# A change to a kernel

A Trainium2 kernel in raw Bass. Each change is traced through the code before it is run; then its result is given, and at the end why.

## The inputs

From the reference program:

~~~python
kernel_name = 'mk_gnn_resnorm_d2_gnn_r8_118ed0'
~~~

The reference program's inputs, by name, type and shape:

~~~text
x: float32 [6250, 256]
src: int32 [106250]
dst: int32 [106250]
edge_weight: float32 [106250]
edge_weight_n2: float32 [106250]
L0_gnn_gamma: float32 [256]
L0_gnn_beta: float32 [256]
L0_gnn_W_in: float32 [256, 256]
L0_gnn_b_in: float32 [256]
L0_gnn_W_out: float32 [256, 256]
L0_gnn_b_out: float32 [256]
L0_gnn_W_x2i: float32 [512, 512]
L0_gnn_b_x2i: float32 [512]
L0_gnn_W_h2h: float32 [256, 512]
L1_gnn_weight: float32 [256, 256]
L1_gnn_bias: float32 [256]
~~~

## The kernel

This version passes the check below. Parts that the changes do not touch are left out, as marked.

~~~python
import concourse.bass as bass
import concourse.mybir as mybir
from contextlib import ExitStack
P = 128
N, D, E = 6250, 256, 106250
NT = -(-N // P)
NTP = NT + 1
FULL = N // P
TAIL = N - FULL * P
CPG = 4
GE = CPG * P
NG = -(-(E // GE + NT) // 8) * 8
NG_PLAIN = -(-(-(-E // GE)) // 8) * 8
NC = NG * CPG
UR = 256
# ... lines 16 to 18 left out
MW = 260
# ... lines 20 to 34 left out
    def __init__(self, engine, semaphore, base=0):
        self.engine, self.semaphore, self.base, self.n = engine, semaphore, base, 0
# ... lines 37 to 45 left out
def over_tiles(engine, step, after=0, lag=1, turn=2):
    peeled = -(-lag // turn)
    for t in range(turn * peeled):
        step(t, t % turn)
    with engine.Fori(peeled, FULL // turn) as i:
        for s in range(turn):
            step(turn * i + s, s)
    for t in range(FULL, FULL + 1 + after):
        step(t, t % turn)
def gnn_program(nc, x, src, dst, edge_weight, edge_weight_n2, gamma, beta, w_in, b_in, w_out, b_out,
                w_x2i, b_x2i, w_h2h, w_l1, b_l1, out):
    ctx = ExitStack()
    with ctx:
        def sb(name, shape, dt=F32):
            return ctx.enter_context(nc.sbuf_tensor(name, shape, dt))
        def dram(name, shape, dt=F32):
            return nc.dram_tensor(name, shape, dt, kind="Internal").ap()
        class Semaphores(dict):
            def __missing__(self, name):
                self[name] = ctx.enter_context(nc.semaphore(name))
                return self[name]
        S = Semaphores()
# ... lines 68 to 76 left out
        work = sb("work", [P, max(6 * NC + 4096, RING * CPG * MW + 4 * GE + RING * 4 * MW)])
# ... lines 78 to 88 left out
        def part_c(k, n=1):
            return flat_c[:, k * NC:(k + n) * NC]
        raw_si, raw_di = area(0, [NC], I32), area(NC, [NC], I32)
        raw_place = area(0, [NC])
        raw = [area((2 + k) * NC, [NC]) for k in range(4)]
        win, mask, scan, rank, half_win, half_unit, upper_half, win_b = (part_c(k) for k in range(8))
        mask_i, scan_i = mask.bitcast(I32), scan.bitcast(I32)
        rec = part_c(8, 4).rearrange("p (c k) -> p c k", k=4)
        reload = part_c(8, 4).rearrange("p (h q k) -> p h q k", h=2, k=4)
        rec_put = sb("rec_put", [P, RING, 4])
        columns = sb("columns", [P, 4 * D + 7 * NC])
        wio = columns[:, 0:4 * D].rearrange("p (k n) -> p k n", k=2)
        slot_f, src_f, place = (columns[:, 4 * D + k * NC:4 * D + (k + 1) * NC] for k in range(3))
        slot, src_id = slot_f.bitcast(I32), src_f.bitcast(I32)
        carried = columns[:, 4 * D + 3 * NC:4 * D + 7 * NC].rearrange("p (c k) -> p c k", k=RW)
        back = columns[:, 0:4 * NU].rearrange("p (c k) -> p c k", k=2)
        wx = sb("wx", [P, 4, 2 * D])
        wh = sb("wh", [P, 2, 2 * D])
        back_id = wh[:, :, :].rearrange("p k n -> p (k n)").bitcast(I32)[:, 0:2 * NU]
        w1 = sb("w1", [P, 2, D])
        gamma_b, beta_b, b1_b = sb("gamma_b", [P, D]), sb("beta_b", [P, D]), sb("b1_b", [P, D])
        bias_b = sb("bias_b", [P, 4 * D])
        bio_b, bx_b = bias_b[:, 0:2 * D], bias_b[:, 2 * D:4 * D]
        mean_b, scale_b = sb("mean_b", [P, D]), sb("scale_b", [P, D])
        eps_c = sb("eps_c", [P, 1])
        dev = sb("dev", [P, 2])
        ident, ones, upper = sb("ident", [P, P]), sb("ones", [P, P]), sb("upper", [P, P])
        iota = sb("iota", [P, P])
        iota_w = sb("iota_w", [P, NTP])
        iota_u = flat_c[:, 12 * NC:12 * NC + NU]
        pcol = sb("pcol", [P, 1])
        cnt, ends, starts = sb("cnt", [P, NTP]), sb("ends", [P, NTP]), sb("starts", [P, NTP])
        alig, aligi = sb("alig", [P, NTP]), sb("aligi", [P, NTP], I32)
        basew, diag = sb("basew", [P, NTP]), sb("diag", [P, NTP])
        endcol = sb("endcol", [P, 1])
        dlow, dhigh = sb("dlow", [P, 2]), sb("dhigh", [P, 2])
        dlowi, dwini = sb("dlowi", [P, 2], I32), sb("dwini", [P, 2], I32)
        wide, widest = sb("wide", [P, 2]), sb("widest", [P, 1])
        flag = sb("flag", [1, 1], I32)
        low_tab = sb("low_tab", [1, NG], I32)
        low_two = sb("low_two", [1, NG // 2], I32)
        four_wins = sb("four_wins", [1, NU // 4], I32)
        wins_f = sb("wins_f", [1, NU // 4])
        pair_row = sb("pair_row", [1, NU // 2], I32)
        fill_row, flat_row = sb("fill_row", [1, NTP], I32), sb("flat_row", [1, 1], I32)
        zeros = sb("zeros", [P, UR // P, MW])
        stage = sb("stage", [P, RING, CPG], I32)
        bn6, mv, rstd = sb("bn6", [P, 2, 6]), sb("mv", [P, 4, 2]), sb("rstd", [P, 4, 1])
        mv_all, rstd_all = sb("mv_all", [P, NT, 2]), sb("rstd_all", [P, NT])
        big = area(0, [RING, CPG, MW])
        hot_at = RING * CPG * MW
        hot = area(hot_at, [2, CPG, P])
        hot_b = [area(hot_at + 1024 + k * GE, [CPG, P]) for k in range(2)] + [v.rearrange("p (a b) -> p a b", b=P) for v in (bio_b, bx_b)]
        hot_w = area(hot_at + 1024, [2, CPG, P])
        tab = area(hot_at + 2048, [2, D])
        place_b = area(hot_at + 2560, [2, GE])
        extra = hot_at + 3584
        cx, cg, ct = (area(extra + a, [n]) for a, n in ((0, D), (D, 3 * D), (4 * D, D)))
        pair = area(hot_at + 2048, [RING, 4, MW])
        gates_in = columns[:, 8 * D:8 * D + GATES * 4 * D].rearrange("p (k n) -> p k n", k=GATES)
        ub, gb = area(2048, [2, 2 * D]), area(3072, [2, 2 * D])
        st = area(hot_at, [2, 4, P])
        node_rows = area(hot_at + 2048, [2, D])
        result = area(3072, [4, D])
        xn, hn = area(hot_at + 1024, [2, D]), area(hot_at + 1536, [2, D])
        shifted = area(hot_at + 1024, [2, 2 * D])
        mean_t = area(hot_at + 2048, [2, P])
        last_hot = [hot[:, k, :, :] for k in range(2)] + [area(hot_at + 2304 + k * GE, [CPG, P]) for k in range(LAST_HOTS - 2)]
        last_rows = [big[:, k, :, 0:D] for k in range(RING)] + [area(hot_at + 2304 + (LAST_HOTS - 2) * GE, [CPG, D])] + [
            columns[:, 4 * NU + k * CPG * D:4 * NU + (k + 1) * CPG * D].rearrange("p (j d) -> p j d", d=D)
            for k in range(LAST_ROWS - RING - 1)]
        xs, xt = area(6 * NC, [RING, 2 * D]), area(6 * NC + 3904, [D])
        shift_t, bio_t, w_t = area(6 * NC + 2048, [2, P]), area(6 * NC + 2304, [4, P]), area(6 * NC + 2880, [8, P])
        const_row = xs[0:1, 2:4, :]
        in_sums = node_a[:, :, :].rearrange("p t d -> p (t d)").rearrange("p (k n) -> p k n", k=2)
        low_tiles = NTP // 2
        in_w_row = flat_c[0:1, low_tiles * MW:low_tiles * MW + NTP * P]
        in_w = sb("in_w", [P, NT])
        const_b = area(0, [2, 2 * D])
        def hot_flat(h):
# ... lines 169 to 175 stand in the diff
            return v.rearrange("(o n) -> o n", o=1)
        PLAIN, ALL = NG_PLAIN // RING, NG // RING
        PAIRS = NU // 2
        PAIRS_T = PAIRS // (PLAIN - FIRST)
        PACKED = NTP // 2
        LOW_BITS, WIN_BITS = 13, 6
        RANKED = 1 + (PACKED + 1) // 2
        BASES_T = 6
        BACK_TURNS = NU // (2 * RING)
        LAST = BACK_TURNS * RING
        LOADS_W = 11 * 16
        STATS = FULL // 2 + 1
        SUMMED = FULL // (2 * RING)
        SQUARED = SUMMED + 1 + FULL // 4
        SHIFTS = SQUARED + 5
        XPAIRS = FULL // 2
        X_SHIFT = 1 + XPAIRS // RING
        PREP = RANKED + 1
        block = ctx.enter_context(nc.Block())
        @block.sync
        def _(sp):
            sp.wait_ge(S["pads_set"], 1)
            full2 = (E - P * GE) // GE
            for a, to in ((src, raw_si), (dst, raw_di), (edge_weight, raw[2]), (edge_weight_n2, raw[3])):
                v = to.rearrange("p (h q) -> p h q", h=2)
                for s, d in ((a[0:P * GE].rearrange("(g q) -> g q", q=GE), v[:, 0, :]),
                             (a[P * GE:(P + full2) * GE].rearrange("(g q) -> g q", q=GE), v[0:full2, 1, :])):
                    sp.dma_start(d, s).then_inc(S["edges_loaded"], 16)
            sp.wait_ge(S["flagged"], 1)
            general = nc.sync.value_load(flag[0:1, 0:1], min_val=0, max_val=1)
            with sp.If(general):
                sp.wait_ge(S["re_empty"], 1)
                for g in range(NG // 16):
                    sp.dma_start(records[g * 16 * GE:(g + 1) * 16 * GE, :].rearrange("(p q) k -> p (q k)", p=P),
                                 rec[:, 0:16 * GE // P, :].rearrange("p q k -> p (q k)")).then_inc(S["re_cleared"], 16)
                sp.wait_ge(S["re_put"], 16 * NC)
                rv = records.rearrange("(h g q) k -> h g (q k)", h=2, q=GE)
                for hh in range(2):
                    sp.dma_start(reload[:, hh, :, :].rearrange("p q k -> p (q k)"), rv[hh]).then_inc(S["re_loaded"], 16)
            sp.wait_ge(S["lows"], 1)
            sp.dma_start(group_row.rearrange("(h g) -> g h", h=2), dlowi[:, :],
                         allow_slow_non_contiguous=True).then_inc(S["low_tabs"], 16)
            sp.dma_start(place_row.rearrange("(h g q) -> g h q", h=2, q=GE),
                         raw_place.rearrange("p (h q) -> p h q", h=2)).then_inc(S["places_stored"], 16)
            sp.wait_ge(S["low_tabs"], 16)
            sp.dma_start(low_tab[:, :], row_view(group_row)).then_inc(S["low_tabs"], 16)
            sp.wait_ge(S["places_stored"], 16)
            sp.wait_ge(S["low_tabs"], 32)
            sp.sem_inc(S["raw_read"], 1)
            def x_load(q, s):
                sp.dma_start(xs[:, s, :].rearrange("p (t d) -> p t d", t=2),
                             x[2 * q * P:(2 * q + 2) * P, :].rearrange("(t p) d -> p t d", p=P)).then_inc(S[f"xs_loaded{s}"], 16)
            sp.dma_start(xt[0:TAIL, :], x[FULL * P:N, :]).then_inc(S["xt_loaded"], 16)
            for q in range(XPAIRS):
                need(sp, S["x_used"], q - RING + 1)
                x_load(q, q % RING)
            for q in range(XPAIRS):
                need(sp, S["x_used"], XPAIRS - RING + q + 1 if q < RING else 0)
                need(sp, S["x_sq_used"], q - RING + 1)
                x_load(q, q % RING)
            sp.wait_ge(S["rows_ready"], 1)
            for w in range(NTP):
                r = nc.sync.value_load(fill_row[0:1, w:w + 1], min_val=0, max_val=NU * UR)
                sp.dma_start(messages[bass.ds(r, UR), :].rearrange("(p j) c -> p j c", p=P), zeros[:, :, :]).then_inc(S["zero_rows"], 16)
            sp.wait_ge(S["const_made"], 1)
            sp.dma_start(const_rows.rearrange("(o k) n -> o (k n)", o=1), const_row.rearrange("p k n -> p (k n)")).then_inc(S["const_moved"], 16)
            sp.wait_ge(S["const_moved"], 16)
            sp.wait_ge(S["prep_mm"], 4)
            sp.dma_start(cx, x[0:P, :]).then_inc(S["cx_loaded"], 16)
            def out_loads(g, s):
                need(sp, S["out_mm"], g - 1)
                r = nc.sync.value_load(low_tab[0:1, bass.ds(g, 1)], min_val=0, max_val=N - P)
                sp.dma_start(tab[:, s % 2, :], x[bass.ds(r, P), :]).then_inc(S[f"out_load{s % 2}"], 16)
                sp.dma_start(place_b[:, s % 2, :],
                             row_view(place_row[bass.ds(g * GE, GE)]).broadcast_to([P, GE])).then_inc(S[f"out_load{s % 2}"], 16)
            def out_turn(i):
                for s in range(RING):
                    out_loads(RING * i + s, s)
                    if s == 2 and is_tile(i):
                        sp.wait_ge(S["c_h"], i + 1)
# ... lines 256 to 298 left out
            sp.dma_start(const_b.rearrange("p k n -> p (k n)"),
                         const_rows.rearrange("(o k) n -> o (k n)", o=1).broadcast_to([P, 4 * D])).then_inc(S["const_moved"], 16)
# ... lines 301 to 329 left out
        def _(pool):
# ... lines 331 to 337 left out
            nc.gpsimd.memset(zeros[:, :, :], 0.0)
# ... lines 339 to 342 left out
            nc.gpsimd.iota(iota_w[:, :], [[1, NTP]], base=0, channel_multiplier=0,
# ... lines 344 to 346 left out
            with pool.If(general):
                pool.wait_ge(S["re_cleared"], 16 * (NG // 16))
                with pool.Fori(0, NC // RING) as i:
# ... lines 350 to 387 left out
            def x_and_new(t, s):
# ... lines 389 to 393 left out
                nc.gpsimd.tensor_tensor(xn[:, s % 2, :], new, gates_in[:, s % GATES, 3 * D:4 * D], ALU.add).then_inc(S["xn_made"], 1)
                y = tile_of(node_c, t)
                pool.wait_ge(S["hn_made"], t + 1)
                nc.gpsimd.tensor_tensor(y, hn[:, s % 2, :], gb[:, s % 2, 0:D], ALU.mult).then_inc(S["e_m"], 1)
# ... lines 398 to 400 left out
                nc.gpsimd.tensor_tensor(y, y, xn[:, s % 2, :], ALU.add).then_inc(S["e_y"], 1)
# ... lines 402 to 416 left out
        def _(act):
# ... lines 418 to 425 left out
            for d, s in ((wio[:, :, 0:D], w_in.rearrange("(k p) n -> p k n", p=P)),
# ... lines 427 to 430 left out
                         (gamma_b[:, :], row_view(gamma).broadcast_to([P, D])),
                         (beta_b[:, :], row_view(beta).broadcast_to([P, D])),
                         (bio_b[:, 0:D], row_view(b_in).broadcast_to([P, D])),
                         (bio_b[:, D:2 * D], row_view(b_out).broadcast_to([P, D])),
                         (bx_b, row_view(b_x2i).broadcast_to([P, 2 * D])),
                         (b1_b[:, :], row_view(b_l1).broadcast_to([P, D]))):
# ... lines 437 to 520 left out
            def gates_step(t, s):
# ... lines 522 to 531 left out
                if is_tile(t - 3):
# ... lines 533 to 537 left out
                    nc.scalar.activation(in_sums[:, :, bass.ds((t - 3) * P, P)], halves(zeros[:, 0, 0:D]), ACT.Copy).then_inc(S["in_cleared"], 1)
# ... lines 539 to 579 left out
        def _(pe):
# ... lines 581 to 650 left out
            nc.tensor.matmul(ps[7][:, 0:NU], ones[0:NT, :], mask[0:NT, 0:NU], start=True, stop=True).then_inc(S["place_sums"], 1)
# ... lines 652 to 831 left out
        def _(dve):
# ... lines 833 to 844 left out
            def mean_of(to, sums, n=N):
                link(V.tensor_scalar(to[:, :], sums[:, 0:D], 1.0 / n, None, ALU.mult))
                link(V.scalar_tensor_tensor(to[:, :], sums[:, D:2 * D], 1.0 / n, to[:, :], ALU.mult, ALU.add))
# ... lines 848 to 860 left out
            with dve.If(general):
# ... lines 862 to 868 left out
                for n in range(8):
                    k, hh = n // 2, n % 2
                    dve.wait_ge(S["re_turned"], n + 1)
                    o = rec[:, hh * NC // 2:(hh + 1) * NC // 2, k].rearrange("p (g j) -> p g j", j=CPG)
# ... lines 873 to 878 left out
                V.tensor_copy(win, mask_i)
                sub(V.tensor_copy(win_b, scan_i))
                sub(V.tensor_scalar(win_b, win_b, float(NT), None, ALU.is_equal))
                sub(V.tensor_tensor(win, win, win_b, ALU.add))
                sub(V.memset(rank, 0.0))
                with dve.Fori(0, NTP) as w:
                    chain = Chain(dve, S["re_count"], w * 4)
                    chain(V.tensor_scalar(mask, win, iota_w[:, bass.ds(w, 1)], None, ALU.is_equal))
                    chain(V.tensor_tensor_scan(scan, mask, mask, 0.0, ALU.add, ALU.max))
                    V.tensor_copy(cnt[:, bass.ds(w, 1)], scan[:, NC - 1:NC])
                    chain(V.tensor_tensor(mask, scan, mask, ALU.mult))
                    chain(V.tensor_tensor(rank, rank, mask, ALU.add))
# ... lines 891 to 894 left out
                sub(V.tensor_scalar(alig[:, :], aligi[:, :], float(GE), None, ALU.add))
                sub(V.tensor_tensor_scan(ends[:, :], alig[:, :], alig[:, :], 0.0, ALU.add, ALU.max))
                sub(V.tensor_tensor(starts[:, :], ends[:, :], alig[:, :], ALU.subtract))
                sub(V.scalar_tensor_tensor(basew[:, :], starts[:, :], -1.0, ps[6][:, 0:NTP], ALU.add, ALU.add))
                with dve.Fori(0, NTP) as w:
                    chain = Chain(dve, S["re_base"], w * 2)
                    chain(V.tensor_scalar(mask, win, iota_w[:, bass.ds(w, 1)], basew[:, bass.ds(w, 1)], ALU.is_equal, ALU.mult))
                    chain(V.tensor_tensor(rank, rank, mask, ALU.add))
                def hand(i):
# ... lines 904 to 906 left out
                    V.tensor_copy(stage[:, :, 0], rank[:, bass.ds(i * RING, RING)]).then_inc(S["re_handed"], 1)
# ... lines 908 to 910 left out
                with dve.Fori(1, NC // RING) as i:
# ... lines 912 to 936 left out
            for n in range(10):
                k, hh = n // 2, n % 2
                dve.wait_ge(S["columns_turned"], n + 1)
                c = slice(hh * NC // 2, (hh + 1) * NC // 2)
# ... lines 941 to 952 left out
            V.tensor_copy(win, mask_i)
            link(V.tensor_copy(carried[:, :, 2], scan_i))
            V.memset(rank, 0.0)
            link(V.tensor_scalar(upper_half, win, float(PACKED), None, ALU.is_ge))
            link(V.scalar_tensor_tensor(half_win, upper_half, -float(PACKED), win, ALU.mult, ALU.add))
            link(V.tensor_scalar(half_unit, upper_half, 4095.0, 1.0, ALU.mult, ALU.add))
# ... lines 959 to 961 left out
            def x_shift(i, s):
                def run():
                    dve.wait_ge(S[f"xs_loaded{s}"], 16 * (i - X_SHIFT + XPAIRS // RING + 1))
                    mean = mean_b[:, :].rearrange("p (o d) -> p o d", o=1).broadcast_to([P, 2, D])
                    v = xs[:, s, :].rearrange("p (t d) -> p t d", t=2)
                    V.tensor_tensor(v, v, mean, ALU.subtract).then_inc(S["x_shifted"], 1)
                return run
            def x_shift_last():
                dve.wait_ge(S["x_sq_used"], XPAIRS - RING + 1)
                V.tensor_tensor(xs[0:TAIL, 0, 0:D], xt[0:TAIL, :], mean_b[0:TAIL, :], ALU.subtract).then_inc(S["x_shifted"], 1)
            def x_variance():
                dve.wait_ge(S["x_sq_used"], XPAIRS + 1)
                mean_of(scale_b, ps[1])
                dve.sem_inc(S["x_var"], 1)
            def x_affine():
                dve.wait_ge(S["x_var"], 2)
                link(V.reciprocal(scale_b[:, :], scale_b[:, :]))
                dve.wait_ge(S["weights"], LOADS_W)
                link(V.tensor_tensor(scale_b[:, :], scale_b[:, :], gamma_b[:, :], ALU.mult))
                link(V.tensor_tensor(mean_b[:, :], mean_b[:, :], scale_b[:, :], ALU.mult))
                link(V.tensor_tensor(mean_b[:, :], beta_b[:, :], mean_b[:, :], ALU.subtract))
                dve.sem_inc(S["x_var"], 1)
            def keep_affine():
                dve.wait_ge(S["affine_turned"], 1)
                V.tensor_copy(dev[:, :], ps[0][:, 0:D].rearrange("p (k n) -> p k n", k=2)[:, :, 0])
                link(V.tensor_copy(shift_t, halves(ps[0][:, D:2 * D])))
                dve.sem_inc(S["affine_kept"], 1)
            def add_biases():
                dve.wait_ge(S["prep_mm"], 1)
                V.tensor_tensor(bio_b, bio_b, ps[1][:, :], ALU.add)
                V.tensor_tensor(bx_b, bx_b, ps[2][:, :], ALU.add)
                for k in range(2):
                    last = V.tensor_scalar(wh[:, k, :], wh[:, k, :], dev[:, k:k + 1], None, ALU.mult)
                link(last)
                dve.sem_inc(S["biases"], 1)
            def scale_product(c):
                dve.wait_ge(S["prep_mm"], 3 + c)
                for k in range(2):
                    last = V.tensor_scalar(wx[:, 2 * c + k, :], ps[1 + 2 * k][:, :], dev[:, k:k + 1], None, ALU.mult)
                link(last)
                dve.sem_inc(S["w_scaled"], 1)
            def hot_in(g, s):
                need(dve, S["in_mm"], g - 1)
                V.tensor_tensor(hot[:, s % 2, :, :], iota[:, :].rearrange("p (o n) -> p o n", o=1).broadcast_to([P, CPG, P]),
                                place[:, bass.ds(g * CPG, CPG)].rearrange("p (c o) -> p c o", o=1).broadcast_to([P, CPG, P]),
                                ALU.is_equal).then_inc(S["in_hot"], 1)
            def two_lows(i, s):
                v = V.value_load(low_two[0:1, bass.ds(2 * i + s // 2, 1)], min_val=0, max_val=((N - P) << LOW_BITS) + N - P)
                return [(v & ((1 << LOW_BITS) - 1)).with_bounds(min_val=0, max_val=N - P),
                        (v >> LOW_BITS).with_bounds(min_val=0, max_val=N - P)]
            def add_in(g, s, low):
                dve.wait_ge(S["in_mm"], g + 1)
                need(dve, S["in_added"], g)
                o = in_sums[:, :, bass.ds(low, P)]
                V.tensor_tensor(o, o, halves(ps[4 + s % 2][:, 0:D]), ALU.add).then_inc(S["in_added"], 1)
            def in_turn(i, beside=(), first=False, last=False):
                for s in range(RING):
                    g = RING * i + s
                    hot_in(g, s)
                    steps = beside[s::RING]
                    for step in steps[:1]:
                        step()
                    if s == 0 and not first:
                        lows = two_lows(i - 1, 2)
                    elif s % 2:
                        lows = two_lows(i, s - 1)
                    if not (first and s == 0):
                        add_in(g - 1, (s - 1) % RING, lows[(s - 1) % 2])
                        if not (last and s > 0):
                            dve.sem_inc(S["may"], 1)
                            stage_in(g + RING - 1, (s - 1) % RING)
                    for step in steps[1:]:
                        step()
            def in_start(lo):
                dve.sem_inc(S["may"], 1)
                for s in range(RING):
                    stage_in(lo * RING + s, s)
            def in_end(hi):
                add_in(hi * RING - 1, RING - 1, two_lows(hi - 1, 2)[1])
            def rank_steps(k):
                def step(n, do):
                    def run():
                        dve.wait_ge(S["rank_chain"], k * 4 + n + 1)
                        do().then_inc(S["rank_chain"], 1)
# ... lines 1046 to 1066 stand in the diff
                return [steps[b * n + a] for a in range(n) for b in range(RING)]
            dve.sem_inc(S["rank_chain"], 1)
            dve.wait_ge(S["low_tabs"], 32)
            lows = low_tab[:, :].rearrange("p (n u) -> p n u", u=2)
            link(V.tensor_scalar(low_two[:, :], lows[:, :, 1], LOW_BITS, None, ALU.logical_shift_left))
            link(V.tensor_tensor(low_two[:, :], low_two[:, :], lows[:, :, 0], ALU.bitwise_or))
            in_turn(0, first=True)
            with dve.Fori(1, X_SHIFT) as i:
                in_turn(i, in_order(rank_steps(2 * i - 2) + rank_steps(2 * i - 1)))
            x_mean()
            with dve.Fori(X_SHIFT, RANKED - 1) as i:
                ranks = rank_steps(2 * i - 2) + rank_steps(2 * i - 1)
                in_turn(i, in_order([step for s in range(RING) for step in ranks[2 * s:2 * s + 2] + [x_shift(i, s)]]))
            x_shift_last()
            in_turn(RANKED - 1, in_order(rank_steps(PACKED - 1)))
            x_variance()
            dve.wait_ge(S["rank_chain"], 4 * PACKED + 1)
            V.tensor_copy(mask_i, rank)
            link(V.tensor_copy(aligi[:, 0:PACKED], cnt[:, 0:PACKED]))
            V.tensor_scalar(scan_i, mask_i, 12, None, ALU.logical_shift_right)
            V.tensor_scalar(aligi[:, PACKED:NTP], aligi[:, 0:PACKED], 12, None, ALU.logical_shift_right)
            link(V.tensor_scalar(aligi[:, 0:PACKED], aligi[:, 0:PACKED], 4095, None, ALU.bitwise_and))
            link(V.tensor_scalar(mask_i, mask_i, 4095, None, ALU.bitwise_and))
            V.tensor_copy(cnt[:, :], aligi[:, :])
            V.tensor_copy(rank, mask_i)
            link(V.tensor_copy(half_unit, scan_i))
            dve.sem_inc(S["counted"], 1)
            link(V.tensor_tensor(half_unit, half_unit, rank, ALU.subtract))
            link(V.tensor_tensor(half_unit, half_unit, upper_half, ALU.mult))
            link(V.tensor_tensor(rank, rank, half_unit, ALU.add))
            dve.wait_ge(S["place_sums"], 1)
            link(V.tensor_copy(aligi[:, :], ps[7][:, 0:NTP]))
            link(V.tensor_scalar(aligi[:, :], aligi[:, :], ~(UR - 1), None, ALU.bitwise_and))
            link(V.tensor_scalar(alig[:, :], aligi[:, :], float(UR), None, ALU.add))
            link(V.tensor_tensor_scan(ends[:, :], alig[:, :], alig[:, :], 0.0, ALU.add, ALU.max))
            link(V.tensor_tensor(starts[:, :], ends[:, :], alig[:, :], ALU.subtract))
            link(V.scalar_tensor_tensor(basew[:, :], starts[:, :], -1.0, ps[6][:, 0:NTP], ALU.add, ALU.add))
            link(V.tensor_tensor(diag[:, :], ends[:, :], ident[:, 0:NTP], ALU.mult))
            link(V.tensor_reduce(endcol[:, :], diag[:, :], AX.X, ALU.add))
            link(V.tensor_scalar(mask[:, 0:NU], iota_u, endcol[:, :], None, ALU.is_ge))
            dve.sem_inc(S["counted"], 1)
            link(V.tensor_scalar(starts[:, :], ends[:, :], float(-UR), None, ALU.add))
            V.tensor_copy(fill_row[:, 0:NT], starts[0:1, 0:NT])
            V.tensor_copy(fill_row[:, NT:NTP], ends[0:1, NT - 1:NT])
            link(V.tensor_copy(flat_row[:, :], starts[0:1, NT - 1:NT]))
            link(V.tensor_scalar(flat_row[:, :], flat_row[:, :], ~(2 * UR - 1), None, ALU.bitwise_and))
            link(V.tensor_copy(starts[0:1, 0:1], flat_row[:, :]))
            V.tensor_scalar(pair_row[:, :], iota_u[0:1, :].rearrange("p (q u) -> p q u", u=2)[:, :, 0], starts[0:1, 0:1],
                            None, ALU.min)
            dve.wait_ge(S["place_sums"], 2)
            wins = ps[7][0:1, 0:NU].rearrange("p (n u) -> p n u", u=4)
            link(V.tensor_copy(wins_f[:, :], wins[:, :, 3]))
            for u in (2, 1, 0):
                link(V.scalar_tensor_tensor(wins_f[:, :], wins_f[:, :], float(1 << WIN_BITS), wins[:, :, u], ALU.mult, ALU.add))
            link(V.tensor_copy(four_wins[:, :], wins_f[:, :]))
            dve.sem_inc(S["rows_ready"], 1)
            dve.sem_inc(S["base_chain"], 1)
            prep = {PREP: x_affine, PREP + 1: keep_affine, PREP + 2: add_biases, PREP + 4: lambda: scale_product(0), PREP + 5: lambda: scale_product(1)}
            for i in range(RANKED, FIRST - 1):
                if i in prep:
                    prep[i]()
                in_turn(i, in_order([step for n in range(BASES_T) for step in base_steps((i - RANKED) * BASES_T + n)]))
            in_turn(FIRST - 1, in_order([step for w in range((FIRST - 1 - RANKED) * BASES_T, NTP) for step in base_steps(w)]),
                    last=True)
            in_end(FIRST)
            dve.wait_ge(S["in_added"], RING * FIRST)
            dve.wait_ge(S["base_chain"], 2 * NTP + 1)
            link(V.tensor_copy(slot, rank))
            dve.sem_inc(S["slots_ready"], 1)
            link(V.memset(in_w_row, 0.0))
            def add_weights(g, h, low):
                dve.wait_ge(S["w_mm"], g + 1)
                need(dve, S["w_added"], g)
                o = in_w_row[:, bass.ds(low, P)]
                V.tensor_tensor(o, o, ps[4 + h][0:1, 0:P], ALU.add).then_inc(S["w_added"], 1)
            def out_turn(i, tiles):
                for s in range(RING):
                    g, h = RING * i + s, s % 2
                    dve.wait_ge(S[f"out_load{h}"], (2 * i + s // 2 + 1) * 32)
                    need(dve, S["out_mm"], g - 1)
                    V.tensor_scalar(hot_flat(h)[:, 0:GE], place_b[:, h, :], pcol[:, :], None, ALU.is_equal).then_inc(S["out_hot"], 1)
# ... lines 1148 to 1152 left out
                    V.tensor_tensor(hot_w[:, h, :, :], iota[:, :].rearrange("p (o n) -> p o n", o=1).broadcast_to([P, CPG, P]),
                                    place[:, bass.ds(g * CPG, CPG)].rearrange("p (c o) -> p c o", o=1).broadcast_to([P, CPG, P]),
                                    ALU.is_equal).then_inc(S["w_hot"], 1)
# ... lines 1156 to 1159 left out
                    if s == 0 and tiles:
# ... lines 1161 to 1164 left out
                        chain(V.tensor_tensor(row, cx, scale_b[:, :], ALU.mult))
                        V.tensor_tensor(row, row, mean_b[:, :], ALU.add).then_inc(S["c_h"], 1)
                    if s == 2 and tiles:
                        dve.wait_ge(S["c_mm"], i + 1)
                        V.tensor_tensor(cg[:, 0:2 * D], ps[7][:, :], bx_b, ALU.add).then_inc(S["c_sum"], 1)
# ... lines 1170 to 1191 left out
            def hot_back(q, k, n):
                dve.wait_ge(S[f"back_load{k}"], 16 * n)
                need(dve, S["back_mm"], 2 * (q - RING + 1))
                V.tensor_tensor(hot_b[k], iota[:, :].rearrange("p (o n) -> p o n", o=1).broadcast_to([P, CPG, P]),
                                pair[:, k, :, D + 2:D + 3].broadcast_to([P, CPG, P]), ALU.is_equal).then_inc(S["back_hot"], 1)
# ... lines 1197 to 1199 left out
            def add_back(q, k, u, w):
# ... lines 1201 to 1203 left out
                V.tensor_tensor(o, o, ps[2 * (k % 2) + u][:, 0:SUMS], ALU.add).then_inc(S["back_added"], 1)
# ... lines 1205 to 1259 left out
            def gates_step(t, s):
                r = 1 - s
                if is_tile(t - 1):
# ... lines 1263 to 1267 left out
                    chain(V.scalar_tensor_tensor(u, const_b[:, 0, :], in_w[:, bass.ds(t - 1, 1)], ps[2 + r][:, :], ALU.mult, ALU.add))
                    chain(V.scalar_tensor_tensor(u, const_b[:, 1, :], node_c[:, bass.ds(t - 1, 1), D], u, ALU.mult, ALU.add))
                    b = (now[0][1] - 1 if now[0] else t - 1) % GATES
                    dve.wait_ge(S[f"gates_load{b}"], gates_loads(t))
                    V.tensor_tensor(u, u, gates_in[:, b, 0:2 * D], ALU.add).then_inc(S["gate_sums"], 1)
                if is_tile(t - 4):
                    stats(tile_of(node_c, t - 4), t - 4, s)
                if is_tile(t - 5):
                    dve.wait_ge(S["e_mv"], t - 4)
                    V.tensor_scalar(mv_all[:, bass.ds(t - 5, 1), :].rearrange("p a d -> p (a d)"), mv[:, r, :], 0.0, None,
                                    ALU.add).then_inc(S["mv_kept"], 1)
# ... lines 1279 to 1285 left out
            def normalise(t):
                V.tensor_scalar(tile_of(node_c, t), tile_of(node_c, t), mv_all[:, bass.ds(t, 1), 0], rstd_all[:, bass.ds(t, 1)],
                                ALU.subtract, ALU.mult).then_inc(S["x1_made"], 1)
# ... lines 1289 to 1341 left out
            def shift_pair(k, s):
                need(dve, S["x1_sq_used"], k - 1)
                mean = mean_b[:, :].rearrange("p (o d) -> p o d", o=1).broadcast_to([P, 2, D])
# ... lines 1345 to 1354 left out
            def inverse_deviation():
                dve.wait_ge(S["d_var"], 2)
                link(V.tensor_scalar(scale_b[:, :], scale_b[:, :], 1e-4, None, ALU.add))
                link(V.reciprocal(scale_b[:, :], scale_b[:, :]))
                dve.sem_inc(S["d_var"], 1)
            def scale_weights():
                dve.wait_ge(S["d_turned"], 1)
                V.tensor_scalar(mean_t, halves(ps[6][:, 0:D]), -1.0, None, ALU.mult)
                link(V.tensor_copy(dev[:, :], ps[7][:, 0:D].rearrange("p (k n) -> p k n", k=2)[:, :, 0]))
                for k in range(2):
                    last = V.tensor_scalar(w1[:, k, :], w1[:, k, :], dev[:, k:k + 1], None, ALU.mult)
# ... lines 1366 to 1370 left out
            def add_shift(t, n):
                bias = b1_b[:, :].rearrange("p (o d) -> p o d", o=1).broadcast_to([P, n, D])
                o = node_c[:, bass.ds(t, n), 0:D]
                V.tensor_tensor(o, o, bias, ALU.add).then_inc(S["x1_biased"], 1)
                dve.wait_ge(S["x1_biased"], 3 * (t // 2 if isinstance(t, int) else now[0] - SHIFTS) + 1)
                for u in range(n):
                    o = tile_of(node_c, t + u)
                    V.scalar_tensor_tensor(o, mean_b[:, :], node_c[:, bass.ds(t + u, 1), D + 1], o, ALU.mult, ALU.add).then_inc(S["x1_biased"], 1)
            def hot_second(g):
                need(dve, S["second_mm"], g - LAST_HOTS + 1)
                for j in range(CPG):
                    last = V.tensor_scalar(last_hot[g % LAST_HOTS][:, j, :], iota[:, :], back[:, g * CPG + j:g * CPG + j + 1, 1],
                                           back[:, g * CPG + j:g * CPG + j + 1, 0], ALU.is_equal, ALU.mult)
                last.then_inc(S["second_hot"], 1)
            def add_second(g, wins):
                dve.wait_ge(S["second_mm"], g + 1)
                for k, w in enumerate(wins):
                    need(dve, S["second_adds"], g * 2 + k)
                    last = V.tensor_tensor(tile_of(node_a, w), tile_of(node_a, w), ps[g % LAST_HOTS][:, k * D:(k + 1) * D], ALU.add)
# ... lines 1390 to 1435 left out
            def second_step(t, s):
# ... lines 1437 to 1440 left out
                if is_tile(t - 1):
                    y = tile_of(node_c, t - 1)
                    dve.wait_ge(S["e_mm"], NT + t)
                    V.tensor_tensor(y, y, ps[2 + r][:, 0:D], ALU.add).then_inc(S["e_y"], 1)
                if is_tile(t - 2):
                    stats(tile_of(node_c, t - 2), NT + t - 2, two % 2)
                if is_tile(t - 4):
                    need(dve, S[f"result_stored{s}"], 16 * ((t - 4) // 4) if isinstance(t, int) else 16 * (now[0] - 1))
                    dve.wait_ge(S["l_rstd"], t - 3)
                    V.tensor_scalar(result[:, s, :], tile_of(node_c, t - 4), mv[:, s, 0:1], rstd[:, s, :],
                                    ALU.subtract, ALU.mult).then_inc(S["result"], 1)
# ... lines 1452 to 1482 left out
~~~

## The check

Each version is built for the chip and then run in the instruction-level simulator with its race detector on. The run must end, and the outputs must be finite and agree with the reference within bounds. A version can fail by a data race, a semaphore race, a deadlock, NaN or inf, wrong values, a read of memory that it has not written, or a refusal by the build. The simulator fills memory that was never written with NaN and refuses most reads of bytes that still belong to an earlier tile. The race detector takes semaphore waits and drains, with what follows from them, as order. Queue order serves between TensorE's matmuls and transposes, except in the row-tile case below; on another engine it does not order a compute instruction's write after an earlier compute instruction's read, whatever the distance. It also counts as data races, when nothing orders them, two engines on one PSUM bank and 32-partition quadrant, reads included; two matmuls from different row tiles of one tiling mode into one bank and quadrant; and two Pool instructions in which different Q7 cores both read or both write the same 16 partitions, the cores being counted from each operand's start partition. A wait on an engine's compute instruction covers its earlier compute instructions. Most reads of SBUF or PSUM bytes last written under another tensor's name are refused, padding included.

## Change 1, to the kernel above

~~~diff
--- before.py
+++ after.py
@@ -169,7 +169,11 @@
             return hot[:, h, :, :].rearrange("p a b -> p (a b)")
         def halves(v):
             return v.rearrange("p (k n) -> p k n", k=2)
-        ps = [ctx.enter_context(nc.psum_tensor(f"ps{i}", [P, 2 * D], F32)) for i in range(8)]
+        def bank(name, n=1):
+            return ctx.enter_context(nc.psum_tensor(name, [P, n * 2 * D], F32))
+        ps_01, two_banks, ps_47 = [bank(f"ps{i}") for i in range(2)], bank("ps23", 2), [bank(f"ps{i}") for i in range(4, 8)]
+        ps = ps_01 + [two_banks[:, k * 2 * D:(k + 1) * 2 * D] for k in range(2)] + ps_47
+        picked = two_banks[:, 0:NC]
         def tile_of(table, t, d=D):
             return table[:, bass.ds(t, 1), 0:d].rearrange("p o d -> p (o d)")
         def row_view(v):
@@ -1046,21 +1050,21 @@
                     return run
                 def pick():
                     V.tensor_scalar(cnt[:, bass.ds(k, 1)], scan[:, NC - 1:NC], 0.0, None, ALU.add)
-                    return V.scalar_tensor_tensor(mask, half_win, iota_w[:, bass.ds(k, 1)], scan, ALU.is_equal, ALU.mult)
-                return [step(0, lambda: V.scalar_tensor_tensor(mask, half_win, iota_w[:, bass.ds(k, 1)], half_unit,
+                    return V.scalar_tensor_tensor(picked, half_win, iota_w[:, bass.ds(k, 1)], scan, ALU.is_equal, ALU.mult)
+                return [step(0, lambda: V.scalar_tensor_tensor(picked, half_win, iota_w[:, bass.ds(k, 1)], half_unit,
                                                                ALU.is_equal, ALU.mult)),
-                        step(1, lambda: V.tensor_tensor_scan(scan, mask, mask, 0.0, ALU.add, ALU.max)),
+                        step(1, lambda: V.tensor_tensor_scan(scan, picked, zeros[:, 0, 0:1].broadcast_to([P, NC]), 0.0, ALU.add, ALU.max)),
                         step(2, pick),
-                        step(3, lambda: V.tensor_tensor(rank, rank, mask, ALU.add))]
+                        step(3, lambda: V.tensor_tensor(rank, rank, picked, ALU.add))]
             def base_steps(w):
                 def step(n, do):
                     def run():
                         dve.wait_ge(S["base_chain"], w * 2 + n + 1)
                         do().then_inc(S["base_chain"], 1)
                     return run
-                return [step(0, lambda: V.tensor_scalar(mask, win, iota_w[:, bass.ds(w, 1)], basew[:, bass.ds(w, 1)],
+                return [step(0, lambda: V.tensor_scalar(picked, win, iota_w[:, bass.ds(w, 1)], basew[:, bass.ds(w, 1)],
                                                         ALU.is_equal, ALU.mult)),
-                        step(1, lambda: V.tensor_tensor(rank, rank, mask, ALU.add))]
+                        step(1, lambda: V.tensor_tensor(rank, rank, picked, ALU.add))]
             def in_order(steps):
                 n = -(-len(steps) // RING)
                 steps = steps + [lambda: None] * (n * RING - len(steps))
~~~

### Trace

1. Hunks in the diff's order.
 - Hunk 1: the eight PSUM tensors become `ps0`, `ps1`, one tensor `ps23` of two banks, and `ps4` to `ps7`. `ps[2]` and `ps[3]` become views of `two_banks`, and `picked = two_banks[:, 0:NC]` is new.
 - Hunk 2, `rank_steps`: the scratch `mask` (SBUF) becomes `picked` in steps 0, 1, 2 and 3. The scan's second operand becomes a broadcast column of `zeros`.
 - Hunk 2, `base_steps`: the scratch `mask` becomes `picked` in both steps. The chains `rank_chain` and `base_chain` keep their counts.

2. Sizes. N = 6250 gives NT = 49, NTP = 50 and FULL = 48. GE = 512 and E // GE = 207, so NG = 256 and NC = 1024. `bank("ps23", 2)` is 1024 fp32, 4096 bytes per partition, which is two banks. The total is 2 + 2 + 4 = 8 banks, exactly PSUM. `picked` is 1024 fp32 and therefore covers all of bank `ps[2]` and all of bank `ps[3]`, on all four quadrants. No space fault.

3. Is each operand legal? The Trainium skill's PSUM page allows a VectorE instruction one tensor input from PSUM. Step 0 reads `half_win` and `half_unit` from SBUF. The scan reads `picked` and `zeros`. `pick` reads `half_win` and `scan`. The add reads `rank` and `picked`. The base steps have at most one such input. Outputs are fp32, a 4-byte dtype. Every instruction keeps to one.

4. Does the changed scan keep its value? Before, the state was max(state + mask, mask); now it is max(state + picked, 0). `half_unit` is 1 or 4096 and the rest is zero, so the state never goes below zero and the two agree. `zeros` is written by `nc.gpsimd.memset(zeros[:, :, :], 0.0)`, which Pool issues before the `iota` into `iota_w`. Step 0 already reads `iota_w`, and a wait on a Pool instruction covers the earlier ones. The DVE's own wait is among the left-out lines, but whichever wait serves `iota_w` serves `zeros` too.

5. Is `picked` written before it is read, with no hazard inside DVE? Each step waits `S["rank_chain"], k * 4 + n + 1` or `S["base_chain"], w * 2 + n + 1` and increments by one. Step 0 for k = 1 waits for 5, reached only after step 3 of k = 0. Scratch reuse on DVE is ordered. `mask` is later written afresh through `mask_i` and `mask[:, 0:NU]`, so no stale read follows from its disuse.

6. Which other accesses reach banks 2 and 3 while these steps run? The group sums go to `ps[4 + s % 2]`, `x_variance` reads `ps[1]`, and the place sums use `ps[7]` and `ps[6]`; those are apart. But the prep functions run between turns that carry base steps: `add_biases` has `V.tensor_tensor(bx_b, bx_b, ps[2][:, :], ALU.add)`, and `scale_product` reads `ps[1 + 2 * k]`, so `ps[1]` and `ps[3]`. TensorE has to fill those banks beforehand.

7. The turns by number. PACKED = 25, so RANKED = 1 + 26 // 2 = 14 and PREP = 15. `xs` occupies 2048 words ahead of `shift_t` at 512 per slot, so RING = 4. Turn i carries base steps for w = (i - 14) * 6 to +5. Turn 15 (`x_affine`) has w = 6 to 11, turn 16 (`keep_affine`) has 12 to 17, turn 17 (`add_biases`) has 18 to 23, turns 19 and 20 (`scale_product`) have 30 to 41. The last prep turn, 20, must lie under FIRST - 1, so all of these turns carry base steps.

8. When can TensorE write `ps[2]`? The bias product needs the shift of the affine form, which `keep_affine` puts in `shift_t` before `dve.sem_inc(S["affine_kept"], 1)`, at the start of turn 16. It must finish before `dve.wait_ge(S["prep_mm"], 1)`, at the start of turn 17 and ahead of that turn's `hot_in`. The write therefore lies in a window that contains turn 16's DVE instructions.

9. Turn 16 by hand. Twelve base steps go through `in_order` with n = 3, so `beside[s::RING]` gives trip s the steps 3s, 3s+1 and 3s+2. Trip s = 3, g = 67, issues `hot_in(67)`, step 9, `add_in(66, ...)`, `dve.sem_inc(S["may"], 1)`, `stage_in`, then steps 10 and 11. Steps 10 and 11 are w = 17: a write of `picked` across both banks and a read of it back. Their only increment is `base_chain`.

10. Could TensorE be held until step 11 ends? The matmul lines are left out. Of the signals in the printed lines, `in_hot` for group 67, `in_added` for group 66 and the last `may` all fire before steps 10 and 11; `hot_in(68)` comes after DVE has waited for `prep_mm`, so it cannot be the guard. Only `base_chain` could serve, and the hunks add no wait to TensorE; before the change the base steps never touched PSUM, so no such wait was needed. In the other direction, steps 10 and 11 have no wait on `prep_mm` either. The first such wait is in turn 17.

11. Consequence. TensorE's write of `ps[2]` and VectorE's write and read of `picked` in the same bank and quadrants have no order. The Trainium skill's PSUM page has a TensorE write colliding with a VectorE access to one bank and quadrant as an error, with writes dropped. The bytes also overlap: either the product is overwritten by `picked` before `add_biases` reads it, or `rank` gets product columns.

12. The remaining place: `ps[3]`. `scale_product(0)` waits `prep_mm` at 3 in turn 19, and its product uses data settled in earlier turns, while turns 17 and 18 run base steps on the same bank. The printed lines show no order there either, so the same conflict recurs.

13. Weighing. Operand rules, bank count, scan value and the DVE chains all hold. The fault met first is the unordered sharing of banks 2 and 3 between TensorE's prep products and VectorE's base steps, from turn 16 on. Wrong values could follow, but the race detector should report the conflict first. The remaining doubt is the unseen TensorE code. The forecast is a data race on PSUM.

Verdict before the run: it fails with a data race (chance of passing: 5 in 100).

### Result

The version failed with a data race.

~~~text
PsumBankConflict: PSUM bank conflict (core 0): PE WRITE(ps23) and the earlier DVE READ(ps23) both use PSUM bank 2, partitions 0-31, and nothing orders them: the earlier instruction is DVE instruction #473 and engine PE is only synchronized with DVE instructions through #472.
Prior Instruction I-14092 : DVE TensorTensor wait:S[base_chain]>=34 out=[dt.float32@node_c_set+3072:[[13000, 128], [1, 1024]]] in=[dt.float32@node_c_set+3072:[[13000, 128], [1, 1024]], dt.float32@ps23_set:[[1024, 128], [1, 1024]]] op=AluOpType.add  update:S[base_chain]++1
Current Instruction I-9007 :  PE Matmult out=[dt.float32@ps23_set:[[1024, 128], [1, 512]]] in=[dt.float32@wh_set:[[1024, 128], [1, 512]], dt.float32@work_set+8192:[[10368, 128], [1, 128]]] start_tensor_calc=True stop_tensor_calc=False tile_size=(128, 128) tile_position=(0, 0) 
~~~

## Trying a fix

Trace step 11 found this sharing. The message's DVE #473 waits `base_chain` 34: w = 16, n = 1, trip step 9, one earlier than its steps 10 and 11. PE reaches #472. Returning `base_steps` to `mask` clears banks 2 and 3, step 12's `ps[3]` included.

~~~diff
--- before.py
+++ after.py
@@ -1063,7 +1063,7 @@
                         do().then_inc(S["base_chain"], 1)
                     return run
-                return [step(0, lambda: V.tensor_scalar(picked, win, iota_w[:, bass.ds(w, 1)], basew[:, bass.ds(w, 1)],
+                return [step(0, lambda: V.tensor_scalar(mask, win, iota_w[:, bass.ds(w, 1)], basew[:, bass.ds(w, 1)],
                                                         ALU.is_equal, ALU.mult)),
-                        step(1, lambda: V.tensor_tensor(rank, rank, picked, ALU.add))]
+                        step(1, lambda: V.tensor_tensor(rank, rank, mask, ALU.add))]
             def in_order(steps):
                 n = -(-len(steps) // RING)
~~~

The base steps again use SBUF scratch, whose TensorE reader is waited for through `place_sums` at 2. The rank steps keep `picked`; their last turn is 13, before the prep products, and the PE's reported synchronization through #472 covers them. Chain counts and PSUM space stay unchanged. The remaining risk is a later left-out use of the joined tensor `ps23`, which the first fault could have hidden. That risk is small. Chance of passing: 91 in 100.

The patched version passed the check.

The run confirms that the base steps' use of `picked` was the fault; on a chip the patched version was not run. The patch cures it, with no wait added. It gives up the part of the change in `base_steps`; `rank_steps` keeps `picked`. So "clears banks 2 and 3" holds for the base steps alone: the rank steps cover both banks up to turn 13. Waits on `base_chain` in the left-out TensorE lines might order the reported pair; none was tried.

## Why change 1 failed

The Trainium skill's PSUM page decides the case: accesses by two engines to one bank and quadrant need an order. It measures errors and wrong data where such accesses overlap in time, so the failing version could fail on a chip too. Before the change these lines were protected because the base steps' scratch was `mask` in SBUF, where no prep product lands.

The trace in hindsight. Steps 8 to 10 decided it: the bias product falls inside turn 16, and late base steps there have only `base_chain` as a signal. The reported access comes before `add_in(66, ...)`, while step 10 followed the two that come after it. The result settles the doubt about the left-out TensorE lines: no wait there covers that read. Steps 8, 10 and 12 rested on those lines. The `ps[3]` conflict of step 12 was never reported by itself; the patched version does not have it, since the base steps have left that bank.

To carry over. When scratch moves from SBUF into PSUM, list every bank it covers and check each other engine's use of those banks during the scratch's whole life, including one-off work placed between the loop's turns. For each use that shares a 32-partition quadrant with the scratch, name the signal that orders it after the scratch accesses before it, and the signal that holds the next scratch access until that use is done.
